# A change to a kernel

A Trainium2 kernel in raw Bass. Each change is traced through the code before it is run; then its result is given, and at the end why.

## The inputs

The reference program's inputs, by name, type and shape:

~~~text
L0_attn_x: float32 [8, 512, 128]
L0_attn_w_q: float32 [128, 1024]
L0_attn_w_kv: float32 [128, 2048]
L0_attn_w_out: float32 [1024, 128]
L0_attn_b_out: float32 [128]
L0_attn_sort_w: float32 [1, 12, 128, 64]
L0_ffn_attn_nw: float32 [128]
L0_ffn_attn_nb: float32 [128]
L0_ffn_wg: float32 [128, 8]
L0_ffn_inter_w: float32 [8, 128, 512]
L0_ffn_inter_b: float32 [8, 512]
L0_ffn_output_w: float32 [8, 512, 128]
L0_ffn_output_b: float32 [8, 128]
L0_ffn_res_inter_w: float32 [128, 512]
L0_ffn_res_inter_b: float32 [512]
L0_ffn_res_output_w: float32 [512, 128]
L0_ffn_res_output_b: float32 [128]
L0_ffn_res_coef: float32 [128, 2]
~~~

## The kernel

This version passes the check below. Parts that the changes do not touch are left out, as marked.

~~~python
from contextlib import ExitStack
import concourse.bass as bass
from concourse import mybir
F32 = mybir.dt.float32
BF16 = mybir.dt.bfloat16
I32 = mybir.dt.int32
ALU = mybir.AluOpType
ACT = mybir.ActivationFunctionType
AX_X = mybir.AxisListType.X
P = 128
TILES = 32
D = 128
DH = 64
# ... lines 14 to 17 left out
W = 8
SEQ = BUCKETS * W
TURNS = 4
TOK = 2 * SEQ
CHUNKS = 4
UNITS = 16
GROUPS = 8
WIN = 10 * W
WIDE = 12 * W
PAD = W + SEQ + 3 * W
EXPERTS = 8
# ... lines 29 to 43 stand in the diff
    nc.vector.tensor_scalar(mean, a, 0.5, None, ALU.mult)
# ... lines 45 to 58 stand in the diff
    steps = []
    for c in chunks:
# ... lines 61 to 84 left out
        if nxt:
            steps += [("own keys", nxt)] + four("kr", nxt)
        if nxt == 3 and following:
# ... lines 88 to 94 stand in the diff
            [("logits", 0), ("logits", 1), ("R",)] + [("q", 0, n) for n in four])
class Banks:
    def __init__(self, steps, base, it=None, per_turn=None):
        self.order = [s for s in steps if s[0] in EMPTIED_BY]
        self.base, self.it, self.per_turn = base, it, per_turn
# ... lines 100 to 106 left out
    def value(self, which, n):
        v = self.base[which] + n
# ... lines 109 to 115 stand in the diff
        return ctx.enter_context(nc.psum_tensor(name, [P, cols], F32))
    def sem(name):
        return ctx.enter_context(nc.semaphore(name))
# ... lines 119 to 140 left out
    ident = sb("ident", P)
# ... lines 142 to 145 left out
    probs = sb("probs", GROUPS * 24)
# ... lines 147 to 154 stand in the diff
    ps_e = psum("ps_e", 1024)
    ps_o = psum("ps_o", 512)
    x_loaded = [sem(f"x_loaded{i}") for i in range(TURNS)]
    w_qkv_loaded = sem("w_qkv_loaded")
    sort_loaded = sem("sort_loaded")
    out_loaded = sem("out_loaded")
# ... lines 161 to 166 stand in the diff
    xt_full = sem("xt_full")
    xt_done = sem("xt_done")
# ... lines 169 to 174 left out
    work_dve = sem("work_dve")
# ... lines 176 to 193 left out
    e_full = sem("e_full")
# ... lines 195 to 202 stand in the diff
    per_turn = Banks(TURN, before_first).count
    def first_banks():
        return Banks(FIRST, before_first)
    def turn_banks(it):
        return Banks(TURN, before_turns, it, per_turn)
    def last_banks():
        return Banks(LAST, {k: before_turns[k] + (TURNS - 1) * per_turn[k] for k in per_turn})
# ... lines 210 to 214 left out
    def bank(banks, job):
        o = banks.nth[job][0] % 2 * 512
        return work[:, o:o + 512]
    block = ctx.enter_context(nc.Block())
    @block.sync
    def _(sp):
# ... lines 221 to 234 left out
        def local_values(banks):
            emptied(sp, banks, ("v", 0, 3))
            for b in range(2):
                for g in range(GROUPS):
                    lo = 1 if g == 0 else 0
                    hi = 9 if g == GROUPS - 1 else 10
# ... lines 241 to 252 stand in the diff
                                 view(v_re, 8 * g, 8, 0, [[256, W], [1, 256]])).then_inc(mixed_loaded, 16)
            if following:
                local_values(banks)
# ... lines 256 to 263 stand in the diff
        def link(ins):
            done[0] += 1
            ins.then_inc(pool_chain, 1)
            pool.wait_ge(pool_chain, done[0])
# ... lines 268 to 273 stand in the diff
        nc.gpsimd.memset(q_diag[:, :], 0.0).then_inc(consts_ready, 1)
# ... lines 275 to 277 left out
        for p0 in (0, 64):
            v = mask_sort[p0:p0 + 64, :].rearrange("p (u t) -> p u t", t=W)
            link(nc.gpsimd.affine_select(out=v, in_=v, compare_op=ALU.is_ge, fill=0.0, base=0,
                                         pattern=[[-8, 8], [0, 8]], channel_multiplier=1))
# ... lines 282 to 292 left out
            link(nc.gpsimd.affine_select(out=last, in_=last, compare_op=ALU.is_ge, fill=OUT_OF_SEQUENCE,
                                         base=55, pattern=[[0, W]], channel_multiplier=-1))
        nc.gpsimd.memset(stat[:, :], 0.0).then_inc(consts_ready, 1)
        pool.wait_ge(out_loaded, 32)
        for i in range(TURNS):
            pool.wait_ge(xn_ready, 2 * i + 2)
            xv = xg[:, PART * i:PART * (i + 1), :]
            nc.gpsimd.tensor_tensor(xv, xv, view(bias_out, 0, P, 0, [[0, PART], [1, D]]), ALU.add).then_inc(x_biased, 1)
        def turn(it, steps, banks):
            for step in steps:
# ... lines 303 to 313 stand in the diff
                        shape, src, m = (2 * GROUPS, W, W), [[W, 2 * GROUPS], [0, W], [1, W]], (mask_sort, [[0, 2 * GROUPS], [W, W], [1, W]])
                    n = shape[0] * shape[1] * shape[2]
                    nc.gpsimd.tensor_tensor(p_wide[:, 0:n].rearrange("p (a m b) -> p a m b", m=shape[1], b=shape[2]),
                                            view(probs, 0, P, 0, src), view(m[0], 0, P, 0, m[1]),
                                            ALU.mult).then_inc(p_spread, 1)
        with pool.Fori(0, TURNS - 1) as it:
            turn(it, TURN, turn_banks(it))
        turn(TURNS - 1, LAST, last_banks())
    @block.scalar
# ... lines 323 to 329 stand in the diff
            dst = xn_cur[:, n * 512:n * 512 + 512] if n < 2 else xn_t[:, (n - 2) * 512:(n - 1) * 512]
            nc.scalar.copy(dst, work[:, (n % 2) * 512:(n % 2) * 512 + 512]).then_inc(xt_done, 1)
        def turn(it, steps, banks):
            def empty(job, dst, src):
                full(act, banks, job)
                nc.scalar.copy(dst, src).then_inc(work_act, 1)
            for step in steps:
# ... lines 337 to 342 stand in the diff
                    g = step[1]
                    empty(step, feats_t[:, g * 512:g * 512 + 512], bank(banks, step))
                elif kind == "R":
# ... lines 346 to 411 left out
    def _(dve):
        done = [0]
        def link(ins):
            done[0] += 1
            ins.then_inc(dve_chain, 1)
# ... lines 417 to 430 stand in the diff
                                    ALU.add).then_inc(xsum_ready, 1)
        def turn(it, steps, banks):
# ... lines 433 to 438 stand in the diff
            def sort_matrix():
                lw = [bank(banks, ("logits", g))[:, 0:(b - a) * 64].rearrange("p (h v) -> p h v", v=BUCKETS)
# ... lines 441 to 481 left out
            def probabilities(u):
                k = 24 if u < 4 else 16
                sv3 = shifted[:, 0:GROUPS * k].rearrange("p (g k) -> p g k", k=k)
                dve.wait_ge(exped, it * UNITS + (u + 1))
                nc.vector.tensor_reduce(stat[:, GROUPS:2 * GROUPS], sv3, AX_X, ALU.add).then_inc(sum_done, 1)
                dve.wait_ge(sum_done, it * UNITS + (u + 1))
                nc.vector.reciprocal(stat[:, 2 * GROUPS:3 * GROUPS], stat[:, GROUPS:2 * GROUPS]).then_inc(inv_done, 1)
                dve.wait_ge(inv_done, it * UNITS + (u + 1))
                if u:
# ... lines 491 to 499 stand in the diff
                    probabilities(step[1])
                elif step[0] == "own keys":
# ... lines 502 to 504 left out
                elif step[0] == "kr":
                    c, n = step[1:]
                    pp, half = divmod(n, 2)
                    full(dve, banks, step)
                    nc.vector.tensor_copy(view(keys_t, 0, P, pp * 16 * P + 64 + half * 4, [[1, 4], [P, 16], [8, 8]]),
                                          bank(banks, step).rearrange("p (t g u) -> p t g u", t=4, g=16)).then_inc(work_dve, 1)
                elif step[0] == "next x":
                    dve.wait_ge(cur_ready, it + 1)
                    bucket_sums()
# ... lines 514 to 521 stand in the diff
        normalise(1)
        dve.wait_ge(consts_ready, 1)
# ... lines 524 to 532 left out
    def _(pe):
# ... lines 534 to 701 left out
        pe.wait_ge(xt_done, TILES // 4)
        pe.wait_ge(out_loaded, 32)
# ... lines 704 to 710 stand in the diff
        return ctx.enter_context(nc.psum_tensor(name, [P, cols], F32))
    def sem(name):
# ... lines 713 to 725 stand in the diff
    res_w1 = sb("res_w1", INTER)
    res_w2 = sb("res_w2", CH * D)
    w1 = [sb(f"w1_{i}", INTER) for i in range(2)]
    w2 = [sb(f"w2_{i}", CH * D) for i in range(2)]
    b2 = sb("b2", E * D)
    res_b2 = sb("res_b2", D)
    vecs = sb("vecs", D)
    cols = sb("cols", VEC)
    ident = sb("ident_b", P)
    before = sb("before", P, BF16)
    ones = sb("ones", P, BF16)
# ... lines 737 to 744 stand in the diff
    chosen = sb("chosen", TILES * E)
    chosen_bf = sb("chosen_bf", TILES * E, BF16)
    s = {n: sb(n, TILES) for n in ("gmax", "cmax", "gsum", "csum", "top", "first", "slot", "kept", "lost", "share")}
    slot_i = sb("slot_i", TILES, I32)
# ... lines 749 to 755 stand in the diff
    moe = nc.dram_tensor("moe", (TOKENS + SLOTS, D), F32, kind="Internal").ap()
    ps_t = psum("ps_t", 1024)
    ps_h = psum("ps_h", 1024)
    ps_o = psum("ps_o_b", 1024)
    ps_g = psum("ps_g", 512)
    ps_l = psum("ps_l", 512)
    weights_in = sem("weights_in")
    gate_in = sem("gate_in")
    blank_ready = sem("blank_ready")
# ... lines 765 to 770 stand in the diff
    root_ready = sem("root_ready_b")
    y_ready = sem("y_ready")
    base_ready = sem("base_ready")
    rows_ready = sem("rows_ready")
    vecs_full = sem("vecs_full")
    vecs_done = sem("vecs_done")
    t_full = sem("t_full")
    t_done = sem("t_done")
    g_full = sem("g_full")
    shift_ready = sem("shift_ready")
    exp_ready = sem("exp_ready")
    chosen_ready = sem("chosen_ready")
    l_full = sem("l_full")
    slots_ready = sem("slots_ready")
    scattered = sem("scattered")
    h_full = sem("h_full")
    h_done = sem("h_done")
# ... lines 788 to 795 stand in the diff
    moe_in = [sem(f"moe_in{i}") for i in range(4)]
    res_added = sem("res_added")
# ... lines 798 to 806 stand in the diff
    def spread(name, n, off=0):
        return view(s[name], 0, P, off, [[1, TILES], [0, n]])
    block = ctx.enter_context(nc.Block())
    @block.sync
    def _(sp):
# ... lines 812 to 814 left out
        sp.dma_start(vecs[c_nb:c_nb + 1, :], A["attn_nb"].rearrange("(a p) -> a p", a=1)).then_inc(weights_in, 16)
        sp.dma_start(w_gate[:, 0:E], A["wg"]).then_inc(gate_in, 16)
        sp.dma_start(w_gate[:, E:E + 2], A["res_coef"]).then_inc(gate_in, 16)
        sp.dma_start(res_w1[:, :], A["res_inter_w"]).then_inc(gate_in, 16)
        sp.dma_start(res_w2[:, :].rearrange("p (c d) -> p c d", d=D),
# ... lines 820 to 858 stand in the diff
        done = [0]
        def link(ins):
# ... lines 861 to 877 stand in the diff
        nc.gpsimd.iota(counts_i[:, 0:E], pattern=[[-1, E]], base=E, channel_multiplier=0)
        link(nc.gpsimd.iota(counts_i[:, E:2 * E], pattern=[[CAP, E]], base=0, channel_multiplier=0))
# ... lines 880 to 896 stand in the diff
            pool.wait_ge(o_done, BANKS + GRP + 1 + e)
# ... lines 898 to 904 stand in the diff
            act.wait_ge(h_full, base + (c + 1))
            nc.scalar.activation(h_t[i][:, c * 512:c * 512 + 512], ps_h[:, (c % 2) * 512:(c % 2) * 512 + 512], GELU,
                                 bias=bias(c)).then_inc(h_done, 1)
# ... lines 908 to 924 stand in the diff
            for i in range(2):
                gelu_steps(act, turn * (2 * CH) + CH * i, i, lambda c: cols[:, c_rb1 + c:c_rb1 + c + 1])
        with act.Fori(0, E // 2) as turn:
            for i in range(2):
                act.wait_ge(xt_full, turn * 2 + (i + 1))
                nc.scalar.activation(xe_t[i][:, :], ps_t[:, i * 512:i * 512 + 512], ACT.Identity,
                                     scale=cols[:, c_nw:c_nw + 1], bias=cols[:, c_nb:c_nb + 1]).then_inc(xt_done, 1)
# ... lines 932 to 934 left out
    def _(dve):
        done = [0]
        def link(ins):
            done[0] += 1
# ... lines 939 to 957 stand in the diff
        nc.vector.tensor_reduce(s["gmax"][:, :], lg[:, :, 0:E], AX_X, ALU.max)
        link(nc.vector.tensor_reduce(s["cmax"][:, :], lg[:, :, E:E + 2], AX_X, ALU.max))
        nc.vector.tensor_tensor(gt[:, :, 0:E], lg[:, :, 0:E], spread("gmax", E), ALU.subtract)
        nc.vector.tensor_tensor(gt[:, :, E:E + 2], lg[:, :, E:E + 2], spread("cmax", 2), ALU.subtract).then_inc(shift_ready, 1)
# ... lines 962 to 985 left out
        link(nc.vector.tensor_tensor(s["lost"][:, :], s["kept"][:, :], spare[:, :], ALU.mult))
        link(nc.vector.tensor_tensor(s["lost"][:, :], spare[:, :], s["lost"][:, :], ALU.subtract))
        nc.vector.tensor_tensor(slot_i[:, :], s["slot"][:, :], s["lost"][:, :], ALU.add).then_inc(slots_ready, 1)
# ... lines 989 to 995 stand in the diff
                rv = res[i][:, :].rearrange("p (t d) -> p t d", d=D)
                dve.wait_ge(o_full, turn * 2 + (i + 1))
                nc.vector.tensor_tensor(rv, ps_o[:, i * 512:i * 512 + 512].rearrange("p (t d) -> p t d", d=D),
                                        view(res_b2, 0, P, 0, [[0, 4], [1, D]]), ALU.add).then_inc(o_done, 1)
                dve.wait_ge(o_done, turn * 2 + (BANKS + i + 1))
# ... lines 1001 to 1049 stand in the diff
                nc.tensor.matmul(ps_h[:, (c % 2) * 512:(c % 2) * 512 + 512], wa[:, c * P:c * P + P], moving,
                                 start=True, stop=True).then_inc(h_full, 1)
        def outer(base, passes, i, wb):
            pe.wait_ge(h_done, base + (BANKS + CH))
            pe.wait_ge(o_done, passes + 1)
            for j in range(4):
                for c in range(CH):
                    last = nc.tensor.matmul(ps_o[:, i * 512 + j * D:i * 512 + j * D + D],
# ... lines 1058 to 1090 stand in the diff
    from concourse import mybir as _mybir
# ... lines 1092 to 1103 left out
~~~

## The check

Each version is built for the chip and then run in the instruction-level simulator with its race detector on. The run must end, and the outputs must be finite and agree with the reference within bounds. A version can fail by a data race, a semaphore race, a deadlock, NaN or inf, wrong values, a read of memory that it has not written, or a refusal by the build. The simulator fills memory that was never written with NaN and refuses most reads of bytes that still belong to an earlier tile.

## Change 1, to the kernel above

~~~diff
--- before.py
+++ after.py
@@ -29,15 +29,18 @@
 CAP = 512
 INTER = 512
 OUT_OF_SEQUENCE = -1.0e30
+PART = TILES // TURNS
+ROW = D + 4
+BLOCK = PART * ROW
 def view(t, part, nparts, offset, dims):
     row = t.shape[1]
     return bass.AP(tensor=t, offset=part * row + offset, ap=[[row, nparts]] + dims)
-def layer_norm_steps(nc, link, x, stats, small, n, eps, var_ready, wait_root):
+def layer_norm_stats(nc, link, x, stats, small, n, eps, var_ready):
     for t in range(n):
         last = nc.vector.bn_stats(stats[:, 6 * t:6 * t + 6], x(t))
     link(last)
     st = stats[:, 0:6 * n].rearrange("p (t s) -> p s t", s=6)
-    mean, rstd, a, b, v = (small[:, i * TILES:i * TILES + n] for i in range(5))
+    mean, _, a, b, v = (small[:, i * PART:i * PART + n] for i in range(5))
     nc.vector.tensor_tensor(a, st[:, 1, :], st[:, 4, :], ALU.add)
     nc.vector.tensor_tensor(b, st[:, 1, :], st[:, 4, :], ALU.subtract)
     link(nc.vector.tensor_tensor(v, st[:, 2, :], st[:, 5, :], ALU.add))
@@ -45,14 +48,23 @@
     nc.vector.tensor_scalar(v, v, 1.0 / D, eps, ALU.mult, ALU.add)
     link(nc.vector.tensor_tensor(b, b, b, ALU.mult))
     nc.vector.scalar_tensor_tensor(v, b, 0.25, v, ALU.mult, ALU.add).then_inc(var_ready, 1)
-    wait_root()
+def layer_norm_scale(nc, link, small, n):
+    _, rstd, a, b, v = (small[:, i * PART:i * PART + n] for i in range(5))
     link(nc.vector.reciprocal(rstd, a))
     link(nc.vector.tensor_tensor(b, rstd, rstd, ALU.mult))
     link(nc.vector.tensor_tensor(b, b, v, ALU.mult))
     link(nc.vector.tensor_scalar(b, b, -0.5, 1.5, ALU.mult, ALU.add))
     link(nc.vector.tensor_tensor(rstd, rstd, b, ALU.mult))
+def layer_norm_rows(nc, small, out, x, n):
+    for t in range(n):
+        last = nc.vector.tensor_scalar(out(t), x(t), small[:, t:t + 1], small[:, PART + t:PART + t + 1],
+                                       ALU.subtract, ALU.mult)
+    return last
 EMPTIED_BY = {"feats": "act", "v": "act", "k": "act", "rt": "act", "q": "act", "kn": "act", "vr": "act",
               "logits": "dve", "kr": "dve", "out": "dve"}
+NORM_AFTER = {("softmax", 1): ("ffn norm", 0), ("values", 1): ("ffn root", 0), ("softmax", 3): ("ffn norm", 1),
+              ("softmax", 4): ("ffn base", 0), ("softmax", 5): ("ffn base", 1), ("values", 4): ("ffn norm", 2),
+              ("values", 5): ("ffn root", 1), ("softmax", 7): ("ffn norm", 3)}
 def plan(chunks, following):
     def four(name, c):
         return [(name, c, n) for n in range(4)]
@@ -88,7 +100,7 @@
             steps.append(("next x",))
         steps.append(("values", u))
     steps += [("out", CHUNKS - 1, 0), ("out", CHUNKS - 1, 1)]
-    return steps
+    return [s for step in steps for s in (step, NORM_AFTER.get(step)) if s]
 def first_plan():
     four = range(4)
     return ([("v", 0, n) for n in four] + [("root",)] + [("feats", g) for g in range(3)] + [("k", 0, n) for n in four] +
@@ -109,7 +121,7 @@
         return v if self.it is None else self.it * self.per_turn[which] + v
     def total(self):
         return {k: self.base[k] + self.count[k] for k in self.base}
-def attention_block(nc, ctx, x_sb, A):
+def attention_block(nc, ctx, x_sb, base_dram, A):
     def sb(name, cols, dt=F32):
         return ctx.enter_context(nc.sbuf_tensor(name, [P, cols], dt))
     def psum(name, cols):
@@ -147,8 +159,10 @@
     p_wide = sb("p_wide", GROUPS * P)
     stat = sb("stat", 3 * GROUPS)
     rstat = sb("rstat", 3 * 16)
-    bn = sb("bn", 6 * TILES)
-    ln_small = sb("ln_small", 5 * TILES)
+    bn = sb("bn", 6 * PART)
+    ln_small = sb("ln_small", 5 * PART)
+    y_tmp = sb("y_tmp", PART * D)
+    base_tmp = sb("base_tmp", PART // 2 * D)
     xn_nat = vals[1]
     work = psum("work", 1024)
     ps_s = psum("ps_s", 1024)
@@ -161,6 +175,12 @@
     ident_ready = sem("ident_ready")
     consts_ready = sem("consts_ready")
     pool_chain = sem("pool_chain")
+    norm_chain = sem("norm_chain")
+    ffn_var = sem("ffn_var")
+    ffn_root = sem("ffn_root")
+    y_ready = sem("y_ready")
+    base_ready = sem("base_ready")
+    base_stored = sem("base_stored")
     var_ready = sem("var_ready")
     root_ready = sem("root_ready")
     xn_ready = sem("xn_ready")
@@ -195,8 +215,10 @@
     e_done = sem("e_done")
     o_full = sem("o_full")
     o_done = sem("o_done")
-    xg = x_sb[:, :].rearrange("p (t d) -> p t d", d=D)
-    PART = TILES // TURNS
+    xg = x_sb[:, :].rearrange("p (t r) -> p t r", r=ROW)[:, PART:, 0:D]
+    def x_tiles(block, t, n):
+        cols = x_sb[:, bass.ds(block * BLOCK + t * ROW, n * ROW)]
+        return cols.rearrange("p (t r) -> p t r", r=ROW)[:, :, 0:D]
     FIRST, TURN, LAST = first_plan(), plan(range(CHUNKS), True), plan(range(CHUNKS), False)
     before_first = {"full": 0, "act": 0, "dve": 0}
     before_turns = Banks(FIRST, before_first).total()
@@ -241,12 +263,17 @@
                     src = BUCKETS * b + GROUPS * g - 1
                     sp.dma_start(view(vals[0], lo * W, (hi - lo) * W, (b * GROUPS + g) * 256, [[1, 256]]),
                                  view(v_nat, src + lo, hi - lo, 0, [[256, W], [1, 256]])).then_inc(loc_loaded, 16)
-        def turn(banks, following):
+        def turn(it, banks, following):
             for c in range(1, CHUNKS):
                 emptied(sp, banks, ("v", c, 3))
                 for g in range(16):
                     sp.dma_start(view(vals[c % 2], 0, 64, g * 256, [[1, 256]]),
                                  view(v_nat, 8 * g, 8, 0, [[256, W], [1, 256]])).then_inc(own_loaded, 16)
+                if c == 2:
+                    for h in range(2):
+                        sp.wait_ge(base_ready, it * 2 + (h + 1))
+                        sp.dma_start(base_dram[bass.ds(it, 1), :, h * 512:h * 512 + 512].rearrange("a p d -> p (a d)"),
+                                     base_tmp[:, :]).then_inc(base_stored, 16)
                 emptied(sp, banks, ("vr", c, 3))
                 for g in range(16):
                     sp.dma_start(view(vals[c % 2], 64, 64, g * 256, [[1, 256]]),
@@ -256,8 +283,9 @@
         sp.wait_ge(consts_ready, 1)
         local_values(first_banks())
         with sp.Fori(0, TURNS - 1) as it:
-            turn(turn_banks(it), True)
-        turn(last_banks(), False)
+            turn(it, turn_banks(it), True)
+        turn(TURNS - 1, last_banks(), False)
+        sp.wait_ge(base_stored, 32 * TURNS)
     @block.gpsimd
     def _(pool):
         done = [0]
@@ -268,6 +296,10 @@
         link(nc.gpsimd.memset(ident[:, :], 0.0))
         nc.gpsimd.affine_select(out=ident[:, :], in_=ident[:, :], compare_op=ALU.not_equal, fill=1.0,
                                 base=0, pattern=[[-1, P]], channel_multiplier=1).then_inc(ident_ready, 1)
+        nc.gpsimd.memset(x_sb[:, 0:BLOCK], 0.0)
+        link(nc.gpsimd.memset(view(x_sb, 0, P, BLOCK + D, [[ROW, TILES], [1, ROW - D]]), 0.0))
+        nc.gpsimd.iota(view(x_sb, 0, P, BLOCK + D, [[ROW, TILES]]).bitcast(I32), pattern=[[P, TILES]], base=0,
+                       channel_multiplier=1)
         nc.gpsimd.memset(vals[0][:, :], 0.0)
         nc.gpsimd.memset(keys_loc[:, :], 0.0)
         nc.gpsimd.memset(r_blk[:, :], 0.0)
@@ -303,11 +335,21 @@
                 if step[0] == "next x":
                     full(pool, banks, ("q", 3, 3))
                     nc.gpsimd.tensor_copy(xn_cur[:, :], xn_t[:, bass.ds(it * TOK, TOK)]).then_inc(cur_ready, 1)
+                elif step[0] == "ffn base":
+                    h = step[1]
+                    pool.wait_ge(y_ready, it + 1)
+                    if h:
+                        pool.wait_ge(base_stored, it * 32 + 16 * h)
+                    nc.gpsimd.tensor_tensor(base_tmp[:, :].rearrange("p (t d) -> p t d", d=D), x_tiles(it, 4 * h, 4),
+                                            y_tmp[:, h * 512:h * 512 + 512].rearrange("p (t d) -> p t d", d=D),
+                                            ALU.add).then_inc(base_ready, 1)
                 elif step[0] == "softmax":
                     u = step[1]
                     pool.wait_ge(p_ready, it * UNITS + (u + 1))
                     if u:
                         pool.wait_ge(e_full, it * UNITS + u)
+                    if u == UNITS - 1:
+                        pool.wait_ge(base_stored, it * 32 + 32)
                     if u < 4:
                         shape, src, m = (GROUPS, 4, 24), [[24, GROUPS], [0, 4], [1, 24]], (mask_loc, [[0, GROUPS], [24, 4], [1, 24]])
                     else:
@@ -323,7 +365,7 @@
     def _(act):
         def root(i):
             act.wait_ge(var_ready, i + 1)
-            nc.scalar.activation(ln_small[:, 2 * TILES:2 * TILES + PART], ln_small[:, 4 * TILES:4 * TILES + PART],
+            nc.scalar.activation(ln_small[:, 2 * PART:3 * PART], ln_small[:, 4 * PART:5 * PART],
                                  ACT.Sqrt).then_inc(root_ready, 1)
         def transposed(n):
             act.wait_ge(xt_full, n + 1)
@@ -337,6 +379,10 @@
                 kind = step[0]
                 if kind == "root":
                     root(1)
+                elif kind == "ffn root":
+                    act.wait_ge(ffn_var, it * 2 + (step[1] + 1))
+                    nc.scalar.activation(ln_small[:, 2 * PART:3 * PART], ln_small[:, 4 * PART:5 * PART],
+                                         ACT.Sqrt).then_inc(ffn_root, 1)
                 elif kind == "feats":
                     if step[1] == 0 and steps is TURN:
                         act.wait_ge(mixed_loaded, it * 768 + 768)
@@ -417,14 +463,13 @@
             dve.wait_ge(dve_chain, done[0])
         def normalise(i):
             dve.wait_ge(x_loaded[i], 16)
-            layer_norm_steps(nc, link, lambda t: xg[:, PART * i + t, :], bn, ln_small, PART, 1e-5,
-                             var_ready, lambda: dve.wait_ge(root_ready, i + 1))
-            for t in range(PART):
-                T = PART * i + t
-                ins = nc.vector.tensor_scalar(xn_nat[:, T * D:T * D + D], xg[:, T, :], ln_small[:, t:t + 1],
-                                              ln_small[:, TILES + t:TILES + t + 1], ALU.subtract, ALU.mult)
-                if t % 4 == 3:
-                    ins.then_inc(xn_ready, 1)
+            layer_norm_stats(nc, link, lambda t: xg[:, PART * i + t, :], bn, ln_small, PART, 1e-5, var_ready)
+            dve.wait_ge(root_ready, i + 1)
+            layer_norm_scale(nc, link, ln_small, PART)
+            for half in range(2):
+                t0 = PART * i + 4 * half
+                layer_norm_rows(nc, ln_small[:, 4 * half:], lambda t: xn_nat[:, (t0 + t) * D:(t0 + t + 1) * D],
+                                lambda t: xg[:, t0 + t, :], 4).then_inc(xn_ready, 1)
             dve.wait_ge(xn_ready, 2 * i + 2)
         def bucket_sums():
             nc.vector.tensor_reduce(xsum_cur[:, :], xn_cur[:, :].rearrange("p (b w) -> p b w", w=W), AX_X,
@@ -433,6 +478,7 @@
             rmax, rsum, rinv = (rstat[:, 16 * k:16 * k + SORT_HEADS] for k in range(3))
             hs = [(0, 8), (8, 12)]
             R_LINKS = 4
+            NORM_LINKS = 2 * (3 + 5) + 1
             def rlink(k, ins):
                 ins.then_inc(r_link, 1)
                 dve.wait_ge(r_link, it * R_LINKS + (R_LINKS + k + 1))
@@ -491,9 +537,35 @@
                     dve.wait_ge(p_spread, it * UNITS + u)
                 nc.vector.tensor_tensor(probs[:, 0:GROUPS * k].rearrange("p (g k) -> p g k", k=k), sv3,
                                         view(stat, 0, P, 2 * GROUPS, [[1, GROUPS], [0, k]]), ALU.mult).then_inc(p_ready, 1)
+            norm_links = [0]
+            def norm_link(ins):
+                norm_links[0] += 1
+                ins.then_inc(norm_chain, 1)
+                dve.wait_ge(norm_chain, it * NORM_LINKS + norm_links[0])
+            def ffn_norm(k):
+                def x(t):
+                    return x_sb[:, bass.ds(it * BLOCK + t * ROW, D)]
+                def y(t):
+                    return y_tmp[:, t * D:t * D + D]
+                if k == 0:
+                    layer_norm_stats(nc, norm_link, x, bn, ln_small, PART, 1e-5, ffn_var)
+                elif k == 1:
+                    dve.wait_ge(ffn_root, it * 2 + 1)
+                    layer_norm_scale(nc, norm_link, ln_small, PART)
+                    layer_norm_rows(nc, ln_small, y, x, PART).then_inc(y_ready, 1)
+                elif k == 2:
+                    dve.wait_ge(y_ready, it + 1)
+                    layer_norm_stats(nc, norm_link, y, bn, ln_small, PART, 1e-12, ffn_var)
+                else:
+                    dve.wait_ge(ffn_root, it * 2 + 2)
+                    layer_norm_scale(nc, norm_link, ln_small, PART)
+                    dve.wait_ge(base_ready, it * 2 + 2)
+                    norm_link(layer_norm_rows(nc, ln_small, x, y, PART))
             for step in steps:
                 if step[0] == "R":
                     sort_matrix()
+                elif step[0] == "ffn norm":
+                    ffn_norm(step[1])
                 elif step[0] == "scores":
                     shifted_scores(step[1])
                 elif step[0] == "softmax":
@@ -514,8 +586,9 @@
                 elif step[0] == "out":
                     n = step[2]
                     full(dve, banks, step)
-                    xs = x_sb[:, bass.ds(it * TOK + n * 512, 512)]
-                    nc.vector.tensor_tensor(xs, xs, bank(banks, step), ALU.add).then_inc(work_dve, 1)
+                    xs = x_tiles(it + 1, 4 * n, 4)
+                    nc.vector.tensor_tensor(xs, xs, bank(banks, step).rearrange("p (t d) -> p t d", d=D),
+                                            ALU.add).then_inc(work_dve, 1)
         normalise(0)
         dve.wait_ge(xt_done, 2)
         bucket_sums()
@@ -704,7 +777,7 @@
         with pe.Fori(0, TURNS - 1) as it:
             turn(it, TURN, turn_banks(it))
         turn(TURNS - 1, LAST, last_banks())
-def feed_forward_block(nc, ctx, x_sb, A, out):
+def feed_forward_block(nc, ctx, x_sb, base_dram, A, out):
     def sb(name, cols, dt=F32):
         return ctx.enter_context(nc.sbuf_tensor(name, [P, cols], dt))
     def psum(name, cols):
@@ -713,13 +786,13 @@
         return ctx.enter_context(nc.semaphore(name))
     E = EXPERTS
     CH = INTER // P
-    ROW = D + 4
     SLOTS = E * CAP
     TOKENS = TILES * P
     GRP = TOKENS // 512
     VEC = E * CH + CH + 2
-    y = sb("y", TOKENS)
-    rows = sb("rows", TILES * ROW)
+    acc = sb("acc", TOKENS)
+    moe_sb = sb("moe_sb", TOKENS)
+    y = sb("y", PART * D)
     a_t = sb("a_t", TOKENS)
     blank = sb("blank", SLOTS // P * ROW)
     w_gate = sb("w_gate", E + 2)
@@ -737,8 +810,8 @@
     rank = sb("rank", E)
     first_slot = sb("first_slot", E)
     spare = sb("spare", TILES)
-    bn = sb("bn_b", 6 * TILES)
-    ln_small = sb("ln_small_b", 5 * TILES)
+    bn = sb("bn_b", 6 * PART)
+    ln_small = sb("ln_small_b", 5 * PART)
     gates = sb("gates", TILES * (E + 2))
     work1 = sb("work1", TILES * E)
     work2 = sb("work2", TILES * E)
@@ -749,7 +822,8 @@
     counts_i = sb("counts_i", 2 * E, I32)
     h_t = [sb(f"h_t{i}", CH * 512) for i in range(2)]
     res = [sb(f"res{i}", 512) for i in range(2)]
-    xe = [sb(f"xe{i}", CAP // P * ROW) for i in range(2)]
+    xe_all = sb("xe_all", E * CAP // P * ROW)
+    xe = [sb(f"xe{i}", CAP) for i in range(2)]
     xe_t = [sb(f"xe_t{i}", CAP) for i in range(2)]
     eo = [sb(f"eo{i}", 512) for i in range(2)]
     disp = nc.dram_tensor("disp", (SLOTS + TOKENS, ROW), F32, kind="Internal").ap()
@@ -765,6 +839,7 @@
     disp_blank = sem("disp_blank")
     moe_blank = sem("moe_blank")
     consts_ready = sem("consts_ready_b")
+    ident_ready = sem("ident_ready_b")
     pool_chain = sem("pool_chain_b")
     dve_chain = sem("dve_chain_b")
     var_ready = sem("var_ready_b")
@@ -788,8 +863,11 @@
     o_full = sem("o_full_b")
     o_done = sem("o_done_b")
     res_link = sem("res_link")
-    xe_loaded = [sem(f"xe_loaded{i}") for i in range(2)]
-    we_loaded = [sem(f"we_loaded{i}") for i in range(2)]
+    base_in = sem("base_in")
+    xe_loaded = [sem(f"xe_loaded{i}") for i in range(E)]
+    w1_loaded = [sem(f"w1_loaded{i}") for i in range(2)]
+    w2_loaded = [sem(f"w2_loaded{i}") for i in range(2)]
+    xe_ready = sem("xe_ready")
     xt_full = sem("xt_full_b")
     xt_done = sem("xt_done_b")
     sent = [sem(f"sent{i}") for i in range(2)]
@@ -798,9 +876,11 @@
     BANKS = 2
     fin = sem("fin")
     stored = sem("stored")
-    xg = x_sb[:, :].rearrange("p (t d) -> p t d", d=D)
+    rg = x_sb[:, :].rearrange("p (t r) -> p t r", r=ROW)[:, PART:, :]
+    x1g = rg[:, TILES - PART:, 0:D]
     yg = y[:, :].rearrange("p (t d) -> p t d", d=D)
-    rg = rows[:, :].rearrange("p (t r) -> p t r", r=ROW)
+    ag = acc[:, :].rearrange("p (t d) -> p t d", d=D)
+    mg = moe_sb[:, :].rearrange("p (t d) -> p t d", d=D)
     gt = gates[:, :].rearrange("p (t e) -> p t e", e=E + 2)
     c_b1, c_rb1, c_nw, c_nb = 0, E * CH, E * CH + CH, E * CH + CH + 1
     GELU = ACT.Gelu_apprx_tanh
@@ -820,39 +900,42 @@
                      A["res_output_w"].rearrange("(c p) d -> p c d", p=P)).then_inc(gate_in, 16)
         sp.dma_start(res_b2[:, :], A["res_output_b"].rearrange("(a d) -> a d", a=1).to_broadcast([P, D])).then_inc(gate_in, 16)
         sp.dma_start(b2[:, :], A["output_b"].rearrange("(a e) d -> a (e d)", a=1).to_broadcast([P, E * D])).then_inc(gate_in, 16)
-        sp.wait_ge(blank_ready, 2)
+        sp.wait_ge(blank_ready, 1)
         sp.dma_start(disp[0:SLOTS, :].rearrange("(e p j) r -> p e (j r)", e=E, p=P),
                      blank[:, :].rearrange("p (e r) -> p e r", e=E)).then_inc(disp_blank, 16)
         sp.dma_start(moe[0:TOKENS, :].rearrange("(t p) d -> p t d", p=P),
                      view(blank, 0, P, 0, [[ROW, TILES], [1, D]])).then_inc(moe_blank, 16)
-        def load_weights(e, i):
-            sp.dma_start(w1[i][:, :], A["inter_w"][bass.ds(e, 1), :, :].rearrange("a p n -> (a p) n")).then_inc(we_loaded[i], 16)
+        sp.dma_start(acc[:, 0:(TURNS - 1) * TOK].rearrange("p (a d) -> p a d", d=TOK),
+                     base_dram[1:TURNS].rearrange("a p d -> p a d")).then_inc(base_in, 16)
+        def load_w1(e, i):
+            sp.dma_start(w1[i][:, :], A["inter_w"][bass.ds(e, 1), :, :].rearrange("a p n -> (a p) n")).then_inc(w1_loaded[i], 16)
+        def load_w2(e, i):
             sp.dma_start(w2[i][:, :].rearrange("p (c d) -> p c d", d=D),
-                         A["output_w"][bass.ds(e, 1), :, :].rearrange("a (c p) d -> p (a c) d", p=P)).then_inc(we_loaded[i], 16)
-        def load_rows(e, i):
-            sp.dma_start(xe[i][:, :], disp[bass.ds(e * CAP, CAP), :].rearrange("(p j) r -> p (j r)", p=P)).then_inc(xe_loaded[i], 16)
+                         A["output_w"][bass.ds(e, 1), :, :].rearrange("a (c p) d -> p (a c) d", p=P)).then_inc(w2_loaded[i], 16)
         for i in range(2):
-            load_weights(i, i)
+            load_w1(i, i)
+            load_w2(i, i)
         sp.wait_ge(scattered, 16 * TILES)
-        for i in range(2):
-            load_rows(i, i)
+        for e in range(E):
+            sp.dma_start(xe_all[:, e * CAP // P * ROW:(e + 1) * CAP // P * ROW],
+                         disp[e * CAP:(e + 1) * CAP, :].rearrange("(p j) r -> p (j r)", p=P)).then_inc(xe_loaded[e], 16)
         with sp.Fori(0, E // 2 - 1) as turn:
             for i in range(2):
+                sp.wait_ge(h_full, turn * (2 * CH) + (GRP * CH + CH * (i + 1)))
+                load_w1(turn * 2 + (2 + i), i)
                 sp.wait_ge(o_full, turn * 2 + (GRP + 1 + i))
-                load_weights(turn * 2 + (2 + i), i)
-                sp.wait_ge(sent[i], turn * 64 + 64)
-                load_rows(turn * 2 + (2 + i), i)
+                load_w2(turn * 2 + (2 + i), i)
         for i in range(2):
             sp.wait_ge(sent[i], 64 * (E // 2))
         for i in range(4):
             t = TILES // 4
-            sp.dma_start(yg[:, t * i:t * i + t, :],
+            sp.dma_start(mg[:, t * i:t * i + t, :],
                          moe[t * P * i:t * P * (i + 1), :].rearrange("(t p) d -> p t d", p=P)).then_inc(moe_in[i], 16)
         for i in range(4):
             t = TILES // 4
             sp.wait_ge(fin, i + 1)
             sp.dma_start(out.rearrange("b (t p) d -> p (b t) d", p=P)[:, t * i:t * i + t, :],
-                         xg[:, t * i:t * i + t, :]).then_inc(stored, 16)
+                         ag[:, t * i:t * i + t, :]).then_inc(stored, 16)
         sp.wait_ge(stored, 64)
     @block.gpsimd
     def _(pool):
@@ -861,17 +944,14 @@
             done[0] += 1
             ins.then_inc(pool_chain, 1)
             pool.wait_ge(pool_chain, done[0])
-        nc.gpsimd.memset(blank[:, :], 0.0)
-        nc.gpsimd.memset(rows[:, :], 0.0)
         nc.gpsimd.memset(before[:, :], 1.0)
         nc.gpsimd.memset(ones[:, :], 1.0)
         link(nc.gpsimd.memset(ident[:, :], 0.0))
+        nc.gpsimd.affine_select(out=ident[:, :], in_=ident[:, :], compare_op=ALU.not_equal, fill=1.0, base=0,
+                                pattern=[[-1, P]], channel_multiplier=1).then_inc(ident_ready, 1)
+        link(nc.gpsimd.memset(blank[:, :], 0.0))
         nc.gpsimd.iota(view(blank, 0, P, D, [[ROW * 4, E], [ROW, 4]]).bitcast(I32),
                        pattern=[[CAP, E], [1, 4]], base=TOKENS, channel_multiplier=4).then_inc(blank_ready, 1)
-        nc.gpsimd.iota(view(rows, 0, P, D, [[ROW, TILES]]).bitcast(I32), pattern=[[P, TILES]], base=0,
-                       channel_multiplier=1).then_inc(blank_ready, 1)
-        nc.gpsimd.affine_select(out=ident[:, :], in_=ident[:, :], compare_op=ALU.not_equal, fill=1.0, base=0,
-                                pattern=[[-1, P]], channel_multiplier=1)
         nc.gpsimd.affine_select(out=before[:, :], in_=before[:, :], compare_op=ALU.is_gt, fill=0.0, base=0,
                                 pattern=[[1, P]], channel_multiplier=-1)
         nc.gpsimd.iota(slot_i[:, :], pattern=[[P, TILES]], base=SLOTS, channel_multiplier=1)
@@ -880,17 +960,12 @@
         nc.gpsimd.tensor_copy(spare[:, :], slot_i[:, :])
         nc.gpsimd.tensor_copy(rank[:, :], counts_i[:, 0:E])
         nc.gpsimd.tensor_copy(first_slot[:, :], counts_i[:, E:2 * E]).then_inc(consts_ready, 1)
-        for i in range(4):
-            t = TILES // 4
-            pool.wait_ge(y_ready, 1)
-            nc.gpsimd.tensor_tensor(xg[:, t * i:t * i + t, :], xg[:, t * i:t * i + t, :], yg[:, t * i:t * i + t, :],
-                                    ALU.add).then_inc(base_ready, 1)
         pool.wait_ge(slots_ready, 1)
         pool.wait_ge(disp_blank, 16)
-        pool.wait_ge(rows_ready, TILES)
+        pool.wait_ge(rows_ready, 1)
         for t in range(TILES):
             nc.gpsimd.indirect_dma_start(out=disp[:, :], out_offset=bass.IndirectOffsetOnAxis(ap=slot_i[:, t:t + 1], axis=0),
-                                         in_=rows[:, t * ROW:t * ROW + ROW], in_offset=None).then_inc(scattered, 16)
+                                         in_=rg[:, t, :], in_offset=None).then_inc(scattered, 16)
         pool.wait_ge(moe_blank, 16)
         for e in range(E):
             i = e % 2
@@ -898,7 +973,7 @@
             for j in range(4):
                 nc.gpsimd.indirect_dma_start(
                     out=moe[:, :],
-                    out_offset=bass.IndirectOffsetOnAxis(ap=view(xe[i], 0, P, j * ROW + D, [[1, 1]]).bitcast(I32), axis=0),
+                    out_offset=bass.IndirectOffsetOnAxis(ap=view(xe_all, 0, P, (4 * e + j) * ROW + D, [[1, 1]]).bitcast(I32), axis=0),
                     in_=eo[i][:, j * D:j * D + D], in_offset=None).then_inc(sent[i], 16)
     def gelu_steps(act, base, i, bias):
         for c in range(CH):
@@ -908,17 +983,23 @@
     @block.scalar
     def _(act):
         act.sem_inc(h_done, BANKS)
+        def columns(groups):
+            for n in groups:
+                act.wait_ge(t_full, n + 1)
+                nc.scalar.activation(a_t[:, n * 512:n * 512 + 512], ps_t[:, (n % 2) * 512:(n % 2) * 512 + 512],
+                                     ACT.Identity, scale=cols[:, c_nw:c_nw + 1],
+                                     bias=cols[:, c_nb:c_nb + 1]).then_inc(t_done, 1)
         for n in range(2):
             act.wait_ge(var_ready, n + 1)
-            nc.scalar.activation(ln_small[:, 2 * TILES:3 * TILES], ln_small[:, 4 * TILES:5 * TILES],
+            nc.scalar.activation(ln_small[:, 2 * PART:3 * PART], ln_small[:, 4 * PART:5 * PART],
                                  ACT.Sqrt).then_inc(root_ready, 1)
-        act.wait_ge(vecs_full, 1)
-        nc.scalar.copy(cols[:, :], ps_l[:, 0:VEC]).then_inc(vecs_done, 1)
-        act.wait_ge(vecs_done, 1)
-        for n in range(GRP):
-            act.wait_ge(t_full, n + 1)
-            nc.scalar.activation(a_t[:, n * 512:n * 512 + 512], ps_t[:, (n % 2) * 512:(n % 2) * 512 + 512], ACT.Identity,
-                                 scale=cols[:, c_nw:c_nw + 1], bias=cols[:, c_nb:c_nb + 1]).then_inc(t_done, 1)
+            if n == 0:
+                act.wait_ge(vecs_full, 1)
+                nc.scalar.copy(cols[:, :], ps_l[:, 0:VEC]).then_inc(vecs_done, 1)
+                act.wait_ge(vecs_done, 1)
+                columns(range(0, 2))
+            else:
+                columns(range(2, GRP))
         act.wait_ge(shift_ready, 1)
         nc.scalar.activation(gates[:, :], gates[:, :], ACT.Exp).then_inc(exp_ready, 1)
         with act.Fori(0, GRP // 2) as turn:
@@ -939,19 +1020,16 @@
             ins.then_inc(dve_chain, 1)
             dve.wait_ge(dve_chain, done[0])
         dve.sem_inc(o_done, BANKS)
-        layer_norm_steps(nc, link, lambda t: xg[:, t, :], bn, ln_small, TILES, 1e-5, var_ready,
-                         lambda: dve.wait_ge(root_ready, 1))
-        for t in range(TILES):
-            ins = nc.vector.tensor_scalar(yg[:, t, :], xg[:, t, :], ln_small[:, t:t + 1],
-                                          ln_small[:, TILES + t:TILES + t + 1], ALU.subtract, ALU.mult)
-        ins.then_inc(y_ready, 1)
-        dve.wait_ge(y_ready, 1)
-        layer_norm_steps(nc, link, lambda t: yg[:, t, :], bn, ln_small, TILES, 1e-12, var_ready,
-                         lambda: dve.wait_ge(root_ready, 2))
-        dve.wait_ge(blank_ready, 2)
-        for t in range(TILES):
-            nc.vector.tensor_scalar(rg[:, t, 0:D], yg[:, t, :], ln_small[:, t:t + 1],
-                                    ln_small[:, TILES + t:TILES + t + 1], ALU.subtract, ALU.mult).then_inc(rows_ready, 1)
+        layer_norm_stats(nc, link, lambda t: x1g[:, t, :], bn, ln_small, PART, 1e-5, var_ready)
+        dve.wait_ge(root_ready, 1)
+        layer_norm_scale(nc, link, ln_small, PART)
+        link(layer_norm_rows(nc, ln_small, lambda t: yg[:, t, :], lambda t: x1g[:, t, :], PART))
+        layer_norm_stats(nc, link, lambda t: yg[:, t, :], bn, ln_small, PART, 1e-12, var_ready)
+        nc.vector.tensor_tensor(ag[:, TILES - PART:, :], x1g, yg, ALU.add).then_inc(base_ready, 1)
+        dve.wait_ge(root_ready, 2)
+        layer_norm_scale(nc, link, ln_small, PART)
+        dve.wait_ge(base_ready, 1)
+        layer_norm_rows(nc, ln_small, lambda t: x1g[:, t, :], lambda t: yg[:, t, :], PART).then_inc(rows_ready, 1)
         dve.wait_ge(consts_ready, 1)
         dve.wait_ge(g_full, 1)
         lg = ps_g[:, 0:TILES * (E + 2)].rearrange("p (t e) -> p t e", e=E + 2)
@@ -989,7 +1067,7 @@
         link(nc.vector.tensor_tensor(s["share"][:, :], s["top"][:, :], s["kept"][:, :], ALU.mult))
         link(nc.vector.tensor_tensor(s["share"][:, :], s["share"][:, :], gt[:, :, E + 1], ALU.mult))
         link(nc.vector.tensor_copy(s["csum"][:, :], gt[:, :, E]))
-        dve.wait_ge(base_ready, 4)
+        dve.wait_ge(base_in, 16)
         dve.wait_ge(gate_in, 96)
         with dve.Fori(0, GRP // 2) as turn:
             for i in range(2):
@@ -1001,49 +1079,63 @@
                 c0 = s["csum"][:, bass.ds(turn * 8 + 4 * i, 4)].unsqueeze(2).to_broadcast([P, 4, D])
                 nc.vector.tensor_tensor(rv, rv, c0, ALU.mult).then_inc(res_link, 1)
                 dve.wait_ge(res_link, turn * 2 + (i + 1))
-                xs = x_sb[:, bass.ds(turn * 1024 + 512 * i, 512)]
+                xs = acc[:, bass.ds(turn * 1024 + 512 * i, 512)]
                 nc.vector.tensor_tensor(xs, xs, res[i][:, :], ALU.add).then_inc(res_added, 1)
-        with dve.Fori(0, E // 2) as turn:
+        def stage(e, i):
+            src = xe_all[:, bass.ds(e * (CAP // P * ROW), CAP // P * ROW)].rearrange("p (j r) -> p j r", r=ROW)
+            nc.vector.tensor_copy(xe[i][:, :].rearrange("p (j d) -> p j d", d=D), src[:, :, 0:D]).then_inc(xe_ready, 1)
+        def add_bias(turn, i):
+            dve.wait_ge(o_full, turn * 2 + (GRP + 1 + i))
+            be = b2[:, bass.ds(turn * (2 * D) + i * D, D)].unsqueeze(1).to_broadcast([P, 4, D])
+            nc.vector.tensor_tensor(eo[i][:, :].rearrange("p (t d) -> p t d", d=D),
+                                    ps_o[:, i * 512:i * 512 + 512].rearrange("p (t d) -> p t d", d=D),
+                                    be, ALU.add).then_inc(o_done, 1)
+        for e in range(E):
+            dve.wait_ge(xe_loaded[e], 16)
+            if e < 2:
+                stage(e, e)
+        with dve.Fori(0, E // 2 - 1) as turn:
             for i in range(2):
-                dve.wait_ge(o_full, turn * 2 + (GRP + 1 + i))
-                be = b2[:, bass.ds(turn * (2 * D) + i * D, D)].unsqueeze(1).to_broadcast([P, 4, D])
-                nc.vector.tensor_tensor(eo[i][:, :].rearrange("p (t d) -> p t d", d=D),
-                                        ps_o[:, i * 512:i * 512 + 512].rearrange("p (t d) -> p t d", d=D),
-                                        be, ALU.add).then_inc(o_done, 1)
+                dve.wait_ge(xt_full, turn * 2 + (i + 1))
+                stage(turn * 2 + (2 + i), i)
+                add_bias(turn, i)
+                dve.wait_ge(sent[i], turn * 64 + 64)
+        for i in range(2):
+            add_bias(E // 2 - 1, i)
         dve.wait_ge(res_added, GRP)
         for i in range(4):
             dve.wait_ge(moe_in[i], 16)
             for t in range(TILES // 4 * i, TILES // 4 * (i + 1)):
-                ins = nc.vector.scalar_tensor_tensor(xg[:, t, :], yg[:, t, :], s["share"][:, t:t + 1], xg[:, t, :],
+                ins = nc.vector.scalar_tensor_tensor(ag[:, t, :], mg[:, t, :], s["share"][:, t:t + 1], ag[:, t, :],
                                                      ALU.mult, ALU.add)
             ins.then_inc(fin, 1)
     @block.tensor
     def _(pe):
-        pe.wait_ge(consts_ready, 1)
+        def columns(groups):
+            for n in groups:
+                if n >= 2:
+                    pe.wait_ge(t_done, n - 1)
+                for t in range(4):
+                    T = 4 * n + t
+                    last = nc.tensor.transpose(ps_t[:, (n % 2) * 512 + t * P:(n % 2) * 512 + t * P + P], rg[:, T, 0:D],
+                                               ident[:, :])
+                last.then_inc(t_full, 1)
+        def gate_logits(groups):
+            for n in groups:
+                pe.wait_ge(t_done, n + 1)
+                for T in range(4 * n, 4 * n + 4):
+                    last = nc.tensor.matmul(ps_g[:, T * (E + 2):(T + 1) * (E + 2)], a_t[:, T * P:T * P + P],
+                                            w_gate[:, :], start=True, stop=True)
+            return last
+        pe.wait_ge(ident_ready, 1)
         pe.wait_ge(weights_in, 64)
         nc.tensor.transpose(ps_l[:, 0:VEC], vecs[0:VEC, :], ident[0:VEC, 0:VEC]).then_inc(vecs_full, 1)
+        columns(range(6))
         pe.wait_ge(gate_in, 96)
-        for n in range(GRP):
-            pe.wait_ge(rows_ready, 4 * n + 4)
-            if n >= 2:
-                pe.wait_ge(t_done, n - 1)
-            for t in range(4):
-                T = 4 * n + t
-                last = nc.tensor.transpose(ps_t[:, (n % 2) * 512 + t * P:(n % 2) * 512 + t * P + P], rg[:, T, 0:D],
-                                           ident[:, :])
-            last.then_inc(t_full, 1)
-        for n in range(GRP):
-            pe.wait_ge(t_done, n + 1)
-            for T in range(4 * n, 4 * n + 4):
-                last = nc.tensor.matmul(ps_g[:, T * (E + 2):(T + 1) * (E + 2)], a_t[:, T * P:T * P + P], w_gate[:, :],
-                                        start=True, stop=True)
-        last.then_inc(g_full, 1)
-        pe.wait_ge(chosen_ready, 1)
-        nc.tensor.matmul(ps_l[:, 64:64 + TILES * E], before[:, :], chosen_bf[:, :], start=True, stop=False)
-        for k in range(1, TILES):
-            last = nc.tensor.matmul(ps_l[:, 64 + k * E:64 + TILES * E], ones[:, :], chosen_bf[:, 0:(TILES - k) * E],
-                                    start=False, stop=(k == TILES - 1))
-        last.then_inc(l_full, 1)
+        gate_logits(range(6))
+        pe.wait_ge(rows_ready, 1)
+        columns(range(6, 8))
+        gate_logits(range(6, 8)).then_inc(g_full, 1)
         def inner(base, wa, moving):
             for c in range(CH):
                 pe.wait_ge(h_done, base + (c + 1))
@@ -1058,33 +1150,59 @@
                                             h_t[i][:, c * 512 + j * P:c * 512 + j * P + P],
                                             wb[:, c * D:c * D + D], start=(c == 0), stop=(c == CH - 1))
             last.then_inc(o_full, 1)
-        with pe.Fori(0, GRP // 2) as turn:
-            for i in range(2):
-                base = turn * (2 * CH) + CH * i
-                inner(base, res_w1, a_t[:, bass.ds(turn * 1024 + 512 * i, 512)])
-                outer(base, turn * 2 + i, i, res_w2)
-        with pe.Fori(0, E // 2) as turn:
-            for i in range(2):
-                base = turn * (2 * CH) + (GRP * CH + CH * i)
-                pe.wait_ge(xe_loaded[i], turn * 16 + 16)
-                for j in range(4):
-                    last = nc.tensor.transpose(ps_t[:, i * 512 + j * P:i * 512 + j * P + P],
-                                               xe[i][:, j * ROW:j * ROW + D], ident[:, :])
-                last.then_inc(xt_full, 1)
-                pe.wait_ge(we_loaded[i], turn * 32 + 32)
-                pe.wait_ge(xt_done, turn * 2 + (i + 1))
-                inner(base, w1[i], xe_t[i][:, :])
-                outer(base, turn * 2 + (GRP + i), i, w2[i])
+        def res_inner(turn, i):
+            inner(turn * (2 * CH) + CH * i, res_w1, a_t[:, bass.ds(turn * 1024 + 512 * i, 512)])
+        def res_outer(turn, i):
+            outer(turn * (2 * CH) + CH * i, turn * 2 + i, i, res_w2)
+        def expert_inner(turn, i):
+            pe.wait_ge(w1_loaded[i], turn * 16 + 16)
+            pe.wait_ge(xe_ready, turn * 2 + (i + 1))
+            for j in range(4):
+                last = nc.tensor.transpose(ps_t[:, i * 512 + j * P:i * 512 + j * P + P], xe[i][:, j * D:j * D + D],
+                                           ident[:, :])
+            last.then_inc(xt_full, 1)
+            pe.wait_ge(xt_done, turn * 2 + (i + 1))
+            inner(turn * (2 * CH) + (GRP * CH + CH * i), w1[i], xe_t[i][:, :])
+        def expert_outer(turn, i):
+            pe.wait_ge(w2_loaded[i], turn * 16 + 16)
+            outer(turn * (2 * CH) + (GRP * CH + CH * i), turn * 2 + (GRP + i), i, w2[i])
+        res_inner(0, 0)
+        pe.wait_ge(chosen_ready, 1)
+        nc.tensor.matmul(ps_l[:, 64:64 + TILES * E], before[:, :], chosen_bf[:, :], start=True, stop=False)
+        for k in range(1, TILES):
+            last = nc.tensor.matmul(ps_l[:, 64 + k * E:64 + TILES * E], ones[:, :], chosen_bf[:, 0:(TILES - k) * E],
+                                    start=False, stop=(k == TILES - 1))
+        last.then_inc(l_full, 1)
+        with pe.Fori(0, GRP // 2 - 1) as turn:
+            res_inner(turn, 1)
+            res_outer(turn, 0)
+            res_inner(turn + 1, 0)
+            res_outer(turn, 1)
+        last_turn = GRP // 2 - 1
+        res_inner(last_turn, 1)
+        res_outer(last_turn, 0)
+        res_outer(last_turn, 1)
+        expert_inner(0, 0)
+        with pe.Fori(0, E // 2 - 1) as turn:
+            expert_inner(turn, 1)
+            expert_outer(turn, 0)
+            expert_inner(turn + 1, 0)
+            expert_outer(turn, 1)
+        last_turn = E // 2 - 1
+        expert_inner(last_turn, 1)
+        expert_outer(last_turn, 0)
+        expert_outer(last_turn, 1)
 _INS = ['x', 'w_q', 'w_kv', 'w_out', 'b_out', 'sort_w']
 _FFN = ['attn_nw', 'attn_nb', 'wg', 'inter_w', 'inter_b', 'output_w', 'output_b', 'res_inter_w', 'res_inter_b',
         'res_output_w', 'res_output_b', 'res_coef']
 def program(nc, A, out):
     with ExitStack() as outer:
-        x_sb = outer.enter_context(nc.sbuf_tensor("x_sb", [P, TILES * D], F32))
+        x_sb = outer.enter_context(nc.sbuf_tensor("x_sb", [P, (TURNS + 1) * BLOCK], F32))
+        base_dram = nc.dram_tensor("base", (TURNS, P, PART * D), F32, kind="Internal").ap()
         with ExitStack() as ctx:
-            attention_block(nc, ctx, x_sb, A)
+            attention_block(nc, ctx, x_sb, base_dram, A)
         with ExitStack() as ctx:
-            feed_forward_block(nc, ctx, x_sb, A, out)
+            feed_forward_block(nc, ctx, x_sb, base_dram, A, out)
 def kernel(**inputs):
     import numpy as _np
     import concourse.bacc as _bacc
~~~

### Trace

1. Hunks in order.
- Constants PART=8, ROW=132, BLOCK=1056. The layer norm is split into stats, scale and rows, with slices of `small` now PART apart.
- NORM_AFTER inserts "ffn norm/root/base" steps into `plan`.
- Attention: bn 48 columns, ln_small 40, y_tmp 1024, base_tmp 512, six new semaphores. `xg` is strided and skips block 0; `x_tiles` is new.
- sp stores base_tmp to base_dram at c==2. Pool zeroes block 0 and row tails, writes the index iota and adds the base. ACT runs two roots per turn. DVE runs ffn_norm 0..3. "out" writes block it+1.
- Feed forward: acc, moe_sb, a small y and xe_all. w1/w2 get separate semaphores. DVE stages xe. PE order is software-pipelined. Only the last block is normalised here.
- program: x_sb is 5*1056 columns, plus base_dram.

2. Layout of x_sb. `xg` is tiles 8..39 of 40, columns 0:128. The tail view starts at 1056+128 and ends at 1184+31*132+4=5280, exactly the end. Turn 0 normalises block 0, which is all zero. "out" in turn it writes `x_tiles(it + 1, 4*n, 4)`: turn 0 writes block 1 and turn 3 writes block 4 (4224..5280). Turns 1, 2 and 3 normalise blocks 1, 2 and 3, leaving block 4 for the second block, whose `x1g = rg[:, TILES - PART:, 0:D]` is tiles 24..31 of rg, block 4. Indices agree.

3. Does the dummy block give NaN? Zeros give v=1e-5, then y=0, then v=1e-12. The root is 1e-6, its reciprocal 1e6, and the correction is 1.5-0.5*1e12*1e-12=1. Finite, and base_dram[0] is never loaded (`base_dram[1:TURNS]`).
Is block 0 written before DVE reads it? Its memset precedes a linked memset, and the `consts_ready` increment follows; DVE waits `consts_ready` before the turns.

4. Slices. Mean is 0..7, rstd 8..15, a 16..23, v 32..39. ACT writes `2 * PART:3 * PART` from `4 * PART:5 * PART`: v into a. In `normalise`, half 1 passes `ln_small[:, 4:]`, so column t is mean 4+t and PART+t is column 12+t, rstd of tile 4+t. Right. xn_ready rises twice per part, as `2 * i + 2` expects.

5. Chain counts. Stats links three times (the last bn_stats, the v sum, b*b) and scale five. Norm 0..3 give 3+5+3+5 and the final rows link: 17 = `2 * (3 + 5) + 1`. `norm_links` is fresh for each traced turn, and it=3 starts at 51 after three loop trips. The final rows of norm 1 are covered by `dve.wait_ge(y_ready, it + 1)`. ffn_var and ffn_root reach 2it+1 and 2it+2.

6. Can the inserted steps deadlock? Norm 1 (after softmax 3) needs root 0, after values 1. Norm 3 (after softmax 7) needs root 1, after values 5. Both roots sit two units earlier, so a softmax running one unit ahead is harmless; the exact interleaving is left out. Pool base 0 needs y_ready from norm 1, earlier. sp at c==2 waits for base_ready 2it+2, issued after softmax 5. It holds back only the chunk 2 mixed rows (`mixed_loaded`) and later, which feed units from 8 on. Pool h=1 waits for 16 more on base_stored, which sp gives after base_ready 2it+1. No cycle in the printed lines.

7. Reuse of base_tmp and y_tmp. Turn 0: pool writes h=0, sp stores it (16), pool waits 16, writes h=1, sp stores it (32). Pool at u=15 waits 32 before turn 1 writes h=0. Turn 1 uses 48 and 64; turn 3 ends at 128 = `32 * TURNS`, awaited by sp. Each wait names all increments so far, as the Trainium skill's page on DMA requires of a completion count. y_tmp is read by pool until base_ready 2it+2; DVE norm 3 waits for that before overwriting x, and norm 1 of the next turn comes later.

8. Does the cross-turn read of x close? DVE "out" writes block it+1, and the next turn's DVE waits on own completions of later instructions (sum_done of softmax 0) before norm 0. ScalarE and VectorE are strict FIFO by the skill's page on TensorE, and those later completions are observed. Pool reads the same rows after y_ready.

9. Feed forward start. PE `columns(range(6))` reads tiles 0..23, finished in attention. Ident is covered by `ident_ready`. `before` and `ones` are read only after `chosen_ready`, and DVE waited `consts_ready` before it. ACT does root 1, cols, columns 0 and 1, root 2, columns 2..7. DVE norm 2 needs only root 1, so root 2 is reachable. rows_ready then releases groups 6 and 7. `blank_ready` now has one increment and one wait for 1. DVE adds x1g+yg into ag, then waits `base_ready` before overwriting x1g.

10. PE passes. h_full order is (0,0),(0,1),(1,0)... and equals ACT's gelu order. outer(0,0) waits all of pass 0's gelus. gelu of (1,0) overwrites h_t[0] only after h_full from inner(1,0), issued behind outer(0,0). The middle trip and the seam (res_outer(3,1), then expert_inner(0,0)) keep this. o_full goes in pass order, and `o_done, passes + 1` with BANKS=2 frees bank i. The `chosen_bf` matmuls use ps_l 64 on; the vector transpose was copied earlier.

11. Experts. stage(0,0) and stage(1,1) give xe_ready 2. Trip 0: DVE waits xt_full 1, stages expert 2 (xe_ready 3), waits o_full 9. PE does inner(0,1) on xe_ready 2, outer(0,0) gives 9, inner(1,0) takes xe_ready 3. Then DVE waits sent[0] 64, which pool reaches from o_done. Trip 1 is the same with +2. The last trip stages 6 and 7, and the tail adds bias for turn 3 with sent at 192. eo[i] is never overwritten while being sent. Pool's indices in xe_all are ordered through o_done, since DVE waited every xe_loaded first.

12. Weights. w1[0] is reloaded after h_full 36, when inner(0,0) is complete; w2[0] after o_full 9. PE waits 16, then 32. sp at o_full 9 does not block inner(1,0), whose w1 reload was issued before. xt_full(1,0) follows inner(0,0) on PE, so xe_t[0] is safe.

13. Could names or rearranges be refused? `sem("y_ready")` and `sem("base_ready")` now exist in both blocks, while other names shared by both carry `_b`. They live in successive ExitStacks; the Trainium skill does not say whether a repeat is refused. The store's `"a p d -> p (a d)"` merges a size-1 dim that is not adjacent in stride; legality is not shown either. Both are open, neither a demonstrated fault.

14. Space. Feed forward sums to about 160 KiB, clear of the roughly 208 usable. Attention grows by 9.6 KiB (x_sb 4736 B, y_tmp and base_tmp 6144 B, less 1056 B); its total cannot be formed. DMA and pool operands are SBUF and DRAM only.

15. Weighing. No race, cycle or wrong index follows from the printed lines. The riskiest new access is the in-place overwrite of x block it by norm 3, closed by `dve.wait_ge(base_ready, it * 2 + 2)`. What remains is a build refusal over the repeated names, the rearrange or attention space. The forecast is a pass.

Verdict before the run: it passes the check (chance of passing: 76 in 100).

### Result

The version passed the check.

## Why change 1 passed

A near version failed with a data race:

~~~text
RaceCondition: Single-core race (core 0)
WRITE(base_tmp) without proper synchronization with prior op READ(base_tmp) that updates base_stored to 32, but this WRITE only waited on base_stored >= 16. The prior op is SDMA packets on HWDGE queue of SP (qSPDynamicHW) engines 0,1,2,3,4,5,6,7,8,9,10,11,12,13,14,15 (#74 on engine 0).
Prior Instruction I-160 :  SP DMACopy out=[dt.float32@base_set:R[SP_tmp_158][[1024, 128], [1, 512]], R64[SP_bcreg1_lo:SP_bcreg1_hi]] in=[dt.float32@base_tmp_set:[[512, 128], [1, 512]], R64[SP_bcreg1_lo:SP_bcreg1_hi]] queue=qSPDynamicHW mode=Copy oob_is_err=True cce_op=AluOpType.bypass single_packet=False ant_dge_precooked=True  update:S[base_stored]+=16
[cut]
~~~

From that version to this one:

~~~diff
--- before.py
+++ after.py
@@ -349,4 +349,6 @@
                     if u:
                         pool.wait_ge(e_full, it * UNITS + u)
+                    if u == UNITS - 1:
+                        pool.wait_ge(base_stored, it * 32 + 32)
                     if u < 4:
                         shape, src, m = (GROUPS, 4, 24), [[24, GROUPS], [0, 4], [1, 24]], (mask_loc, [[0, GROUPS], [24, 4], [1, 24]])
~~~

The place where the near version breaks is reuse of `base_tmp` across turns: pool writes it twice a turn, and SP stores each half with a DMA that adds 16 to `base_stored`.

Within a turn the second write is held by `pool.wait_ge(base_stored, it * 32 + 16 * h)` under `if h:`. The first write of a turn has no such wait; its `y_ready` wait covers `y_tmp`, not SP's read of `base_tmp`. What holds it is the wait one turn earlier: at `u == UNITS - 1`, `pool.wait_ge(base_stored, it * 32 + 32)`. After turn 0 that is 32, so both stores have completed before turn 1 writes; after turn 1 it is 64.

The near version lacks only those two lines. Its message says the DMA read of `base_tmp` updates `base_stored` to 32, while the later write had waited only for 16. The printed part of the message gives no id for the write. By the code it is the h=0 write of turn 1: it is the first write after the store that reaches 32, and pool had by then waited only for 16, at h=1 of turn 0. The rule comes from the message and the skill's DMA page: only the full completion count shows that a DMA is done.

The added wait makes no cycle in the printed lines. SP's second store needs `base_ready` at `it * 2 + 2`, which pool gives at `("ffn base", 1)`, placed after softmax 5 and so before softmax 15.

The trace in hindsight. Step 7 decided it. It walked `base_stored` through 16, 32, 48, 64 and 128 and named the u=15 wait that the near version lacks. Step 15 ranked another access as riskiest, the overwrite of x in norm 3; that access is also ordered, but it is not the one the near run shows failing.



The pass settles the doubts of steps 13 and 14 for this build: the repeated names `y_ready` and `base_ready`, the rearrange `"a p d -> p (a d)"`, and the attention block's space, which could not be summed. Step 6 rested partly on left-out lines for the exact interleaving and for which units the chunk 2 rows feed. Behaviour on a chip: not run.

To carry over. When a loop gains a staging buffer that a DMA drains more than once per trip, follow the completion count across the back edge: the first write of the next trip needs a wait for the last store of the previous one.
